# A change to a kernel

A Trainium2 kernel in raw Bass. Each change is traced through the code before it is run; then its result is given, and at the end why.

## The inputs

From the reference program:

~~~python
kernel_name = 'mk_decoder_postln_d1_seqx_r4_22a964'
~~~

The reference program's inputs, by name, type and shape:

~~~text
x: float32 [32, 256, 256]
ctx_1024: float32 [32, 120, 256]
L0_attn_latent_w: float32 [256, 72]
L0_attn_latent_b: float32 [72]
L0_attn_Wd_w: float32 [16, 256, 72]
L0_attn_Wd_b: float32 [16, 72]
L0_attn_out_w: float32 [1152, 256]
L0_attn_out_b: float32 [256]
L0_xattn_Wq: float32 [256, 16, 64]
L0_xattn_Wk: float32 [256, 16, 64]
L0_xattn_Wv: float32 [256, 16, 64]
L0_xattn_Wo: float32 [16, 64, 256]
L0_ffn_gate_w: float32 [16, 256]
L0_ffn_Wg: float32 [16, 512, 256]
L0_ffn_Wu: float32 [16, 512, 256]
L0_ffn_Wd: float32 [16, 256, 512]
L0_ffn_Ws_g: float32 [512, 256]
L0_ffn_Ws_u: float32 [512, 256]
L0_ffn_Ws_d: float32 [256, 512]
~~~

## The kernel

This version passes the check below. Parts that the changes do not touch are left out, as marked.

~~~python
from collections import namedtuple
from contextlib import ExitStack
import numpy as np
import concourse.bass as bass
from concourse import mybir
F32 = mybir.dt.float32
F32R = mybir.dt.float32r
U32 = mybir.dt.uint32
ALU = mybir.AluOpType
ACT = mybir.ActivationFunctionType
AXIS = mybir.AxisListType
P = 128
B, T, C = 32, 256, 256
H, L = 16, 72
S, DH = 120, 64
E, F = 16, 512
CAP = int(T * 2.0 / E)
KC = C // P
TT = T // P
# ... lines 20 to 24 left out
FT = F // P
GB = P // E
NG = B // GB
REST = 2 * L - P
# ... lines 29 to 32 left out
EPS = 1e-5
# ... lines 34 to 36 left out
Later = namedtuple("Later", "own base")
def need(eng, sem, count):
    if not isinstance(count, int) or count > 0:
        if isinstance(sem, Later):
            eng.wait_ge(sem.own, sem.base + count)
        else:
            eng.wait_ge(sem, count)
def need_alone(eng, sem, count, spare):
    need(eng, sem, count)
    if not isinstance(count, int) or count > 0:
        eng.sem_inc(spare, 1)
def upto(J, g, per=1, more=0):
    return J * (BODY * per) + (per * (g + 1) + more)
def upto_seq(J, b, per=1, more=0):
    return J * (SEQS * per) + (per * (b + 1) + more)
def upto_pair(J, pr, per=1, more=0):
    return J * (SEQS // 2 * per) + (per * (pr + 1) + more)
def upto_two(J, b, per=1, more=0):
    return J * (2 * per) + (per * (b + 1) + more)
# ... lines 56 to 61 left out
def two_exists(J, b):
    return not isinstance(J, int) or 0 <= 2 * J + b < B
def over_bodies(eng, body, first, end, after, begin=0):
    for J in range(begin, first):
# ... lines 66 to 69 left out
    for J in range(end, after):
        body(J)
def three(pe, out, stat_hi, stat_lo, mov_hi, mov_lo, start, stop):
    pe.matmul(out, stat_hi, mov_hi, start=start, stop=False, skip_group_check=True)
    pe.matmul(out, stat_hi, mov_lo, start=False, stop=False, skip_group_check=True)
    return pe.matmul(out, stat_lo, mov_hi, start=False, stop=stop, skip_group_check=True)
# ... lines 76 to 80 left out
class Alloc:
# ... lines 82 to 85 left out
    def sb(self, name, shape, dt=F32):
        return self.ctx.enter_context(self.nc.sbuf_tensor(f"{self.tag}_{name}", shape, dt))
# ... lines 88 to 95 left out
def f32(ap):
    return ap.bitcast(F32)
# ... lines 98 to 102 left out
SA_GROUPS = SA_BODY // (2 * NP)
GROUP = 2 * NP
GROUPS = B // 2
def upto_slot(J, g, per=1, more=0):
    return J * (SA_BODY * per) + (per * (g + 1) + more)
def upto_group(J, c, per=1, more=0):
    return J * (SA_GROUPS * per) + (per * (c + 1) + more)
def upto_row(J, c, i, per=1, more=0):
    return J * (2 * SA_GROUPS * per) + (per * (2 * c + i + 1) + more)
def upto_tile(J, t, per=1, more=0):
# ... lines 113 to 128 left out
TILE_MOVES = [sum(moves(piece) for piece in pieces(j)) for j in range(QT)]
def moved(J, t):
    later, t = divmod(t, SA_GROUPS * QT)
    own = [n for k, n in enumerate(TILE_MOVES * SA_GROUPS) if k % 2 == t % 2]
# ... lines 133 to 149 left out
        self.x_in, self.c_in = [al.sem(f"x_in{i}") for i in range(2)], al.sem("c_in")
        self.x1_out = [al.sem(f"x1_out{i}") for i in range(2)]
        self.o_mm, self.o_read = al.sem("sa_o_mm"), al.sem("sa_o_read")
    def flat(self, n):
        return [part[:].rearrange("p k n -> p (k n)") for part in self.w[CROSS[n]]]
def self_attention(nc, al, bank, ident, cross, d):
# ... lines 156 to 171 left out
    with ExitStack() as first:
        first.enter_context(nc.sbuf_tensor("sa_between", [P, (RING + 4) * 2 * 3 * P - 2 * KC * DIRECT * P], F32))
# ... lines 174 to 178 left out
        first.enter_context(nc.sbuf_tensor("sa_below", [P, 4 * RING * T + 2 * TT * C - used], F32))
# ... lines 180 to 183 left out
    x_res = al.sb("x_res", [P, 2, TT, C])
    res = al.sb("res", [P, 2, TT, C])
    x1 = al.sb("x1", [P, 2, TT, C])
    al.sb("behind", [P, 2 * H * C - 4 * RING * T - 3 * 2 * TT * C])
    obias, half = al.sb("obias", [P, C]), al.sb("half", [P, TT])
    stats, meanvar = al.sb("stats", [P, 2, TT, 6]), al.sb("meanvar", [P, 2, TT, 2])
    var_eps, rstd = al.sb("var_eps", [P, 2, TT]), al.sb("rstd", [P, 2, TT])
# ... lines 191 to 205 left out
    xT_in = al.sem("xT_in")
    res_in = [al.sem(f"res_in{i}") for i in range(2)]
    x1_out, o_mm, o_read = cross.x1_out, cross.o_mm, cross.o_read
# ... lines 209 to 220 left out
    st_done, mv_done, ve_done, rstd_done, x1_done = (
        al.sem("st_done"), al.sem("mv_done"), al.sem("ve_done"), al.sem("rstd_done"), al.sem("x1_done"))
    spare_dve, spare_pool, spare_sp = cross.spare["dve"], cross.spare["pool"], cross.spare["sp"]
# ... lines 224 to 238 left out
    READ, STATS, RSTD, X1 = (LAST + OL + 1, LAST + OL + 2), (GROUP + 14, 2 * GROUP + 2), (GROUP + 15, 2 * GROUP + 3), (2 * GROUP + 2, 2 * GROUP + 5)
# ... lines 240 to 258 left out
    def sync(sp):
# ... lines 260 to 272 left out
        for to, name in ((lbias, "lbias"), (hbias, "hbias"), (qbias, "qbias")):
# ... lines 274 to 314 left out
        def slot(J, m):
# ... lines 316 to 334 left out
            if t is not None and group_exists(J, c):
# ... lines 336 to 338 left out
                for h, lo, end, row in pieces(j):
# ... lines 340 to 348 left out
                    if lo < REST:
                        to = min(end, REST)
# ... lines 351 to 727 left out
    done = {"const": Later(const, 8), "xT_in": Later(xT_in, 32 * GROUPS), "res_in": [Later(res_in[i], 16 * GROUPS) for i in range(2)],
# ... lines 729 to 735 left out
def cross_attention(nc, al, bank, ident, weight_of, token_of, first, cross, d):
    al.sb("cross", [P, len(CROSS) * 2 * KC * H * DH])
# ... lines 738 to 753 left out
    half = al.sb("half", [P, TT])
# ... lines 755 to 763 left out
    x_res, res = al.sb("x_res", [P, TT, C]), al.sb("res", [P, TT, C])
    stats, meanvar = al.sb("stats", [P, TT, 6]), al.sb("meanvar", [P, TT, 2])
    var_eps, rstd = al.sb("var_eps", [P, TT]), al.sb("rstd", [P, TT])
# ... lines 767 to 778 left out
    x_in, c_in, res_in = cross.x_in, cross.c_in, al.sem("res_in")
    x2_out, x2T_out, o_mm, o_read, col_done = first.x2_out, first.x2T_out, first.o_mm, first.o_read, first.col_done
# ... lines 781 to 789 left out
    st_done, mv_done, ve_done, rstd_done, x2_done = (
        al.sem("st_done"), al.sem("mv_done"), al.sem("ve_done"), al.sem("rstd_done"), al.sem("x2_done"))
# ... lines 792 to 796 left out
    spare_dve, spare_pool, spare_act, spare_pe, spare_sp = (first.spare[n] for n in ("dve", "pool", "act", "pe", "sp"))
# ... lines 798 to 1038 left out
    def scalar(act):
        def slot(J, m):
# ... lines 1041 to 1051 left out
            if isinstance(J, int) and J == 0 and m == GATE_SPLIT:
                act.wait_ge(gate_in, 16)
                act.activation(gate[:, :, 0], gate_raw[:], ACT.Copy).then_inc(gatehi_done, 1)
            if m % NP in (1, 2) and seq_exists(J, m // NP):
                b, n = m // NP, m % NP - 1
                if isinstance(J, int) and J == 0 and m == 1:
                    act.wait_ge(cross.o_mm, B * NP)
# ... lines 1059 to 1066 left out
            if step_exists(J, g):
# ... lines 1068 to 1070 left out
                act.activation(q_hi[:, r], qk_bank(J, g)[:, 0:T], ACT.Copy).then_inc(qhi_done, 1)
# ... lines 1072 to 1080 left out
            if step_exists(J, g):
# ... lines 1082 to 1084 left out
                act.activation(c_hi[:, r], CX[:, 0:T], ACT.Copy).then_inc(cxhi_done, 1)
            g = m - TL
            if step_exists(J, g):
# ... lines 1088 to 1090 left out
                act.activation(pT_hi[:, r].rearrange("s h t -> s (h t)"), TR[0:S, :], ACT.Copy).then_inc(pThi_done, 1)
            if m % NP == X2T % NP and seq_exists(J, (m - X2T) // NP):
# ... lines 1093 to 1096 left out
                act.activation(x2T[:, 0].rearrange("p k t -> p (k t)"), XT[:], ACT.Copy).then_inc(x2Thi_done, 1)
            if m % NP == GATE % NP and seq_exists(J, (m - GATE) // NP):
# ... lines 1099 to 1101 left out
                act.activation(logits_T[:], GATE_T, ACT.Copy).then_inc(gT_done, 1)
# ... lines 1103 to 1116 left out
            if isinstance(J, int) and J == BODIES and m in W0_HI:
# ... lines 1118 to 1120 left out
                act.activation(first.hi[:, at], first.raw[:, at], ACT.Copy).then_inc(first.hi_done, 1)
            if isinstance(J, int) and J == BODIES and m in W1_HI:
# ... lines 1123 to 1126 left out
                act.activation(first.next_hi[:, at], first.next_raw[:, at], ACT.Copy).then_inc(first.hi_done, 1)
        return slot
    def vector(dve):
        def slot(J, m):
            if m % (2 * NP) == 0 and seq_exists(J, m // NP):
                need(dve, chi_done, upto_pair(J, m // (2 * NP)))
                dve.tensor_tensor(cT_lo[:], cT_raw[:], f32(cT_hi[:]), ALU.subtract).then_inc(clo_done, 1)
            if m % NP == 0 and seq_exists(J, m // NP):
                b = m // NP
                need(dve, xThi_done, upto_seq(J, b))
                dve.tensor_tensor(xT_lo[:, b % 2].rearrange("p k t -> p (k t)"), XT[:],
                                  f32(xT_hi[:, b % 2].rearrange("p k t -> p (k t)")), ALU.subtract).then_inc(xTlo_done, 1)
            if isinstance(J, int) and J == 0 and m == GATE_SPLIT:
                dve.wait_ge(gatehi_done, 1)
                dve.tensor_tensor(gate[:, :, 1], gate_raw[:], f32(gate[:, :, 0]), ALU.subtract).then_inc(gate_done, 1)
            if m % NP in (1, 2) and seq_exists(J, m // NP):
                b, n = m // NP, m % NP - 1
                if isinstance(J, int) and J == 0 and m == 1:
                    dve.wait_ge(cross.o_mm, B * NP)
# ... lines 1146 to 1151 left out
            if m % NP == NORM % NP and seq_exists(J, (m - NORM) // NP):
# ... lines 1153 to 1155 left out
                dve.tensor_tensor(res[:].rearrange("p t c -> p (t c)"), O[:, 0:TT * C],
                                  x_res[:].rearrange("p t c -> p (t c)"), ALU.add).then_inc(o_read, 1)
# ... lines 1158 to 1169 left out
            if step_exists(J, g):
# ... lines 1171 to 1174 left out
                dve.tensor_tensor(q_lo[:, r], qk_bank(J, g)[:, 0:T], f32(q_hi[:, r]), ALU.subtract).then_inc(qlo_done, 1)
# ... lines 1176 to 1182 left out
            if step_exists(J, g):
                r = g % RING
                need(dve, cxhi_done, upto(J, g))
                dve.tensor_tensor(c_lo[:, r], CX[:, 0:T], f32(c_hi[:, r]), ALU.subtract).then_inc(cxlo_done, 1)
            g = m - TL
            if step_exists(J, g):
                r = g % RING
                need(dve, pThi_done, upto(J, g))
                dve.tensor_tensor(pT_lo[:, r].rearrange("s h t -> s (h t)"), TR[0:S, :],
                                  f32(pT_hi[:, r].rearrange("s h t -> s (h t)")), ALU.subtract).then_inc(pTlo_done, 1)
# ... lines 1193 to 1200 left out
            if m % NP == NORM % NP and seq_exists(J, (m - NORM) // NP):
                b = (m - NORM) // NP
                need(dve, o_read, upto_seq(J, b))
                for t in range(TT):
                    dve.bn_stats(stats[:, t], res[:, t]).then_inc(st_done, 1)
                need_alone(dve, st_done, upto_seq(J, b, TT), spare_dve)
                for t in range(TT):
                    dve.bn_aggr(meanvar[:, t], stats[:, t]).then_inc(mv_done, 1)
                need(dve, mv_done, upto_seq(J, b, TT))
                dve.tensor_scalar(var_eps[:], meanvar[:, :, 1], EPS, None, ALU.add).then_inc(ve_done, 1)
            if m % NP == X2T % NP and seq_exists(J, (m - X2T) // NP):
                b = (m - X2T) // NP
                need(dve, x2Thi_done, upto_seq(J, b))
                dve.tensor_tensor(x2T[:, 1].rearrange("p k t -> p (k t)"), XT[:],
                                  f32(x2T[:, 0].rearrange("p k t -> p (k t)")), ALU.subtract).then_inc(x2Tlo_done, 1)
            if m % NP == (GATE + 1) % NP and seq_exists(J, (m - GATE - 1) // NP):
# ... lines 1217 to 1220 left out
                dve.tensor_reduce(logits[:, b % SEQS], LOGITS.rearrange("p (t h e) -> p t e h", h=2, e=E), AXIS.X,
                                  ALU.add).then_inc(g_done, 1)
            u = group_at(J, m, SOFT)
            if u is not None:
# ... lines 1225 to 1228 left out
                dve.tensor_tensor(ex[:], rows_of, bc(best[:]), ALU.subtract).then_inc(soft, 1)
            u = group_at(J, m, SOFT + 1)
            if u is not None:
                need(dve, soft_exp, J + (u + 1))
                dve.tensor_reduce(rows_total[:], ex[:], AXIS.X, ALU.add).then_inc(soft, 1)
# ... lines 1234 to 1273 left out
            if isinstance(J, int) and J == BODIES and m in W0_HI:
# ... lines 1275 to 1277 left out
                dve.tensor_tensor(first.lo[:, at], first.raw[:, at], f32(first.hi[:, at]), ALU.subtract).then_inc(first.lo_done, 1)
            if isinstance(J, int) and J == BODIES and m == W1_DOWN:
                dve.wait_ge(first.hi_done, 6)
                dve.tensor_tensor(first.next_lo[:, WD], first.next_raw[:, WD], f32(first.next_hi[:, WD]),
                                  ALU.subtract).then_inc(first.lo_done, 1)
        return slot
    return Engines(sync, gpsimd, tensor, scalar, vector)
CHUNK = 512
CHUNKS = B * CAP // CHUNK
XBODY = 2 * CHUNKS
# ... lines 1288 to 1327 left out
class FirstExpert:
    def __init__(self, al):
        with ExitStack() as lent:
# ... lines 1331 to 1334 left out
            lent.enter_context(al.nc.sbuf_tensor("first_between", [P, 2 * N_W], F32))
            self.next_hi, self.next_lo = (lent.enter_context(al.nc.sbuf_tensor(f"next_w_{n}", [P, N_W], F32R)) for n in ("hi", "lo"))
        self.x_in = [al.sem(f"first_x_in{i}") for i in range(2)]
# ... lines 1338 to 1341 left out
        self.o_mm, self.o_read, self.col_done = al.sem("ca_o_mm"), al.sem("ca_o_read"), al.sem("col_done")
class ExpertWeights:
    def __init__(self, al, first):
# ... lines 1345 to 1348 left out
        shared = [(n, [P, k, KC * F // k]) for n, k in (("sg", KC), ("su", KC), ("sd", FT))]
# ... lines 1350 to 1353 left out
        self.shared = list(zip(raw, hi, lo))
# ... lines 1355 to 1359 left out
def experts(al, bank, ident, weight_of, token_of, ahead, first, done, d):
# ... lines 1361 to 1365 left out
    act_g = al.sb("act_g", [P, 2, CHUNK])
    hid = al.sb("hid", [P, 2, CHUNK])
    h_hi, h_lo = al.split("h", [P, 2, FT, CHUNK])
    out = al.sb("out", [P, 2, CHUNK // P, C])
    x_in = first.x_in
    added = [al.sem(f"added{i}") for i in range(2)]
    xhi_done, xlo_done = done["qhi_done"], done["ylo_done"]
    tokens_done, to_tokens_done, x_tr = done["x1_done"], done["xres_done"], done["s_mm"]
    spare_pool, spare_act, spare_dve = (first.spare[n] for n in ("pool", "act", "dve"))
    g_mm, u_mm, gelu_done, hid_done = done["pv_mm"], al.sem("u_mm"), done["yhi_done"], al.sem("hid_done")
    hhi_done, hlo_done = al.sem("hhi_done"), al.sem("hlo_done")
    d_mm, act_out, dve_out = done["p_tr"], al.sem("act_out"), al.sem("dve_out")
    DB, GB, UB = bank[2:4], bank[4:6], bank[6:8]
    def xt_bank(J, n):
        return DB if isinstance(J, int) and J == 0 and n < 2 else bank[0:2]
# ... lines 1381 to 1387 stand in the diff
    y = al.sb("y", [P, 2, TT, C])
# ... lines 1389 to 1395 stand in the diff
    SGL, SDL, SNL = 0, 1, 2
    FP = FT // 2
# ... lines 1398 to 1403 stand in the diff
        return not isinstance(J, int) or 0 <= XBODY * J + n < E * CHUNKS
    def added_by(J, n):
        return J * (8 * XBODY * TILES) + 16 * TILES * (n // 2 + 1)
    def of_chunk(J, n):
        if isinstance(J, int) and 0 <= XBODY * J + n < XBODY:
            return (XBODY * J + n) % 2, (XBODY * J + n) // 2
        return n // CHUNKS % 2, n % CHUNKS
    def expert_at(J, n):
        if isinstance(J, int) and 0 <= XBODY * J + n < XBODY:
            return (XBODY * J + n) % 2
# ... lines 1414 to 1418 left out
    GL, DL = 1, 2
# ... lines 1420 to 1430 left out
    def sync(sp):
        def part(J, n, f):
            if f == 0:
                e = n // CHUNKS
                if exists(J, n) and n % CHUNKS == 0 and not (isinstance(J, int) and J == 0):
# ... lines 1436 to 1440 left out
                    if isinstance(J, int) and J == 1:
                        for k, (at, name, inner) in enumerate(((WG, "eg", F), (WU, "eu", F), (WD, "ed", C))):
                            sp.wait_ge(hid_done, FT * e + k + 1)
# ... lines 1444 to 1447 left out
                if isinstance(J, int) and J == 1 and n == 2:
                    sp.wait_ge(first.o_mm, B * NP)
                    for k, ((raw, _, _), name) in enumerate(zip(ahead.shared, ("sg", "su", "sd"))):
                        sp.wait_ge(hid_done, 2 * FT + k + 1)
                        sp.dma_start(raw[:], d[name].rearrange("(k p) n -> p k n", p=P)).then_inc(ahead.shared_in, 16)
        def shared_body(J):
            for i in range(2):
                if two_exists(J, i):
                    need(sp, su_mm, upto_two(J, i - 2, FP))
                    sp.dma_start(f32(sx[:, i].rearrange("p h k t -> p (h k t)")), d["x2T"][J * 2 + i]).then_inc(sx_in[i].own, 16)
                if two_exists(J, i - 2):
# ... lines 1459 to 1477 stand in the diff
            if f != ROWS:
                return
            i, (e, c), new = n % 2, of_chunk(J, n), n % CHUNKS == 0 and not (isinstance(J, int) and J == 0)
            if exists(J, n):
                if new:
                    need_alone(pool, x_tr, n_of(J, (e - 1) * CHUNKS - 1), spare_pool)
                    pool.tensor_copy(tokens[:, e], token_of[:, J * 2 + e]).then_inc(tokens_done.own, 1)
                    need_alone(pool, tokens_done, J * 2 + (e - 1), spare_pool)
                if not (isinstance(J, int) and J == 0 and n < 2):
# ... lines 1487 to 1492 left out
                    for t in range(TILES):
                        j = c * TILES + t
                        pool.indirect_dma_start(x_raw[:, i, t], None, d["x2"].rearrange("b t c -> (b t) c"),
                                                bass.IndirectOffsetOnAxis(ap=of[:, j:j + 1], axis=0)).then_inc(x_in[i], 16)
            m = n - XBODY
            if exists(J, m):
                e, c = of_chunk(J, m)
                new = n % CHUNKS == 0 and not (isinstance(J, int) and J == 1)
                if new:
                    for k in range(2):
                        need_alone(pool, added[k], added_by(J, m - 2 + k), spare_pool)
                    pool.tensor_copy(to_tokens[:, e], token_of[:, J * 2 + (e - 2)]).then_inc(to_tokens_done.own, 1)
                    need_alone(pool, to_tokens_done, J * 2 + (e - 3), spare_pool)
# ... lines 1506 to 1508 left out
                need_alone(pool, added[1 - i], added_by(J, m - 1), spare_pool)
                need_alone(pool, act_out, n_of(J, m), spare_pool)
                need_alone(pool, dve_out, n_of(J, m), spare_pool)
                of = token_of[:, e] if isinstance(J, int) and J == 1 else to_tokens[:, e]
                for t in range(TILES):
                    j = c * TILES + t
                    pool.indirect_dma_start(d["acc"].rearrange("b t c -> (b t) c"),
                                            bass.IndirectOffsetOnAxis(ap=of[:, j:j + 1], axis=0), out[:, i, t], None,
# ... lines 1517 to 1523 stand in the diff
            pool.memset(half[:], -0.5).then_inc(const.own, 1)
            need(pool, const, 1)
            over_bodies(pool, shared_body, 2, B // 2, B // 2 + 2)
        return part, shared
    def tensor(pe):
        def split_done(J, n, part):
            e, _ = of_chunk(J, n)
            if isinstance(J, int) and J * XBODY + n < XBODY:
# ... lines 1532 to 1537 left out
        def part(J, m, f):
            n = m - GL
            if exists(J, n) and f < FT:
# ... lines 1541 to 1544 left out
                if isinstance(J, int) and J == 0 and n == 0 and f == 1:
                    pe.wait_ge(first.o_read, B)
                wg, wu = [(weights(w_hi, e, part, F), weights(w_lo, e, part, F)) for part in (WG, WU)]
                fs = slice(f * P, f * P + P)
                need(pe, gelu_done, n_of(J, n, FT, f - FT - 1))
                for k in range(KC):
                    mm = three(pe, GB[f % 2][:], wg[0][:, k, fs], wg[1][:, k, fs], x_hi[:, i, k], x_lo[:, i, k],
                               k == 0, k == KC - 1)
                mm.then_inc(g_mm.own, 1)
                need(pe, hid_done, n_of(J, n, FT, f - FT - 1))
                for k in range(KC):
                    mm = three(pe, UB[f % 2][:], wu[0][:, k, fs], wu[1][:, k, fs], x_hi[:, i, k], x_lo[:, i, k],
                               k == 0, k == KC - 1)
                mm.then_inc(u_mm, 1)
            if f == ROWS:
                rows(J, m)
# ... lines 1561 to 1566 stand in the diff
                i = n % 2
                if isinstance(J, int) and J == 0 and n == 2:
                    pe.wait_ge(first.col_done, BODIES)
                need(pe, x_in[i], J * (8 * XBODY * TILES) + 16 * TILES * (n // 2 + 1))
                need(pe, xlo_done, n_of(J, n - 1))
                for k in range(KC):
                    for t in range(TILES):
                        mm = pe.transpose(xt_bank(J, n)[k][:, t * P:t * P + P], x_raw[:, i, t, k * P:k * P + P], ident[:])
                mm.then_inc(x_tr.own, 1)
        def down_half(n, second):
            if exists(0, n):
# ... lines 1578 to 1585 left out
                for f in range(FT // 2, FT) if second else range(FT // 2):
                    need(pe, hlo_done, n_of(0, n, FT, f - FT + 1))
                    for t in range(CHUNK // P):
                        ts = slice(t * P, t * P + P)
                        to = DB[t // 2][:, (t % 2) * C:(t % 2) * C + C]
                        mm = three(pe, to, h_hi[:, i, f, ts], h_lo[:, i, f, ts], wd[0][:, f], wd[1][:, f],
                                   f == 0 and t % 2 == 0, f == FT - 1)
                        if f == FT - 1 and t % 2:
                            mm.then_inc(d_mm.own, 1)
        def down(J, n):
            if exists(J, n):
                i, (e, _) = n % 2, of_chunk(J, n)
                split_done(J, n, 1)
                need(pe, hlo_done, n_of(J, n, FT))
                need(pe, act_out, n_of(J, n - 1))
                need(pe, dve_out, n_of(J, n - 1))
                wd = weights(w_hi, e, WD, C), weights(w_lo, e, WD, C)
                for t in range(CHUNK // P):
                    ts = slice(t * P, t * P + P)
                    to = DB[t // 2][:, (t % 2) * C:(t % 2) * C + C]
                    for f in range(FT):
# ... lines 1607 to 1631 stand in the diff
                    if starts(J, b):
                        pe.wait_ge(act_out, ALL)
                    if starts(J, b, 1):
                        pe.wait_ge(dve_out, ALL)
                    need(pe, shlo_done, upto_two(J, b, FP))
# ... lines 1637 to 1646 stand in the diff
    def scalar(act):
        def split(J, e, part):
            at = PARTS[part]
            if part == 0:
                need(act, w_in[e], J * 48 + 48)
                need(act, u_mm, n_of(J, last_use(J, e), FT))
            need(act, d_mm, n_of(J, last_use(J, e) if part else last_use(J, e) - 1, 2))
            act.activation(w_hi[e][:, at], w_raw[e][:, at], ACT.Copy).then_inc(whi_done, 1)
        def part(J, m, f):
# ... lines 1656 to 1660 left out
            if exists(J, n):
                i = n % 2
                if f == 0:
                    need(act, d_mm, n_of(J, n - 2, 2))
                if f < FT:
                    need(act, g_mm, n_of(J, n, FT, f - FT + 1))
                    need(act, hid_done, n_of(J, n, FT, f - FT - 1))
                    act.activation(act_g[:, f % 2], GB[f % 2][:], ACT.Gelu).then_inc(gelu_done.own, 1)
                if 0 < f <= FT:
                    need(act, hid_done, n_of(J, n, FT, f - FT))
                    act.activation(h_hi[:, i, f - 1], hid[:, (f - 1) % 2], ACT.Copy).then_inc(hhi_done, 1)
            if f == ROWS:
                if isinstance(J, int) and J == 1 and m == 3:
                    act.wait_ge(ahead.shared_in, 48)
                    for raw, hi, _ in ahead.shared:
# ... lines 1676 to 1681 stand in the diff
        def rows(J, n):
            if exists(J, n):
                i = n % 2
                need(act, x_tr, n_of(J, n))
                need(act, u_mm, n_of(J, n - 2, FT))
                for k in range(KC):
                    ins = act.activation(x_hi[:, i, k], xt_bank(J, n)[k][:], ACT.Copy)
                ins.then_inc(xhi_done.own, 1)
        def evict(J, n):
            if exists(J, n):
                i, (_, c) = n % 2, of_chunk(J, n)
                if isinstance(J, int) and J == 0 and n == 0:
                    act.wait_ge(first.col_done, BODIES)
                need(act, added[i], added_by(J, n - 2))
                need_alone(act, d_mm, n_of(J, n, 2, -1), spare_act)
                for t in range(2):
                    j = c * TILES + t
# ... lines 1699 to 1724 stand in the diff
    def vector(dve):
        def split(J, e, part):
            at = PARTS[part]
            need(dve, whi_done, split_by(J, e, part))
            dve.tensor_tensor(w_lo[e][:, at], w_raw[e][:, at], f32(w_hi[e][:, at]), ALU.subtract).then_inc(wlo_done, 1)
        def part(J, m, f):
            if f == 0 and splits(J, m):
# ... lines 1732 to 1735 left out
            if exists(J, n):
                i = n % 2
                if f < FT:
                    need(dve, u_mm, n_of(J, n, FT, f - FT + 1))
                    need(dve, gelu_done, n_of(J, n, FT, f - FT + 1))
                    need(dve, hhi_done, n_of(J, n, FT, f - FT - 1))
                    need(dve, hlo_done, n_of(J, n, FT, f - FT - 1))
                    dve.tensor_tensor(hid[:, f % 2], act_g[:, f % 2], UB[f % 2][:], ALU.mult).then_inc(hid_done, 1)
                if 0 < f <= FT:
                    need(dve, hhi_done, n_of(J, n, FT, f - FT))
                    dve.tensor_tensor(h_lo[:, i, f - 1], hid[:, (f - 1) % 2], f32(h_hi[:, i, f - 1]),
                                      ALU.subtract).then_inc(hlo_done, 1)
            if f == ROWS:
                if isinstance(J, int) and J == 1 and m == 3:
                    for k, (raw, hi, lo) in enumerate(ahead.shared):
                        dve.wait_ge(ahead.shared_hi, k + 1)
# ... lines 1752 to 1757 stand in the diff
        def rows(J, n):
            if exists(J, n):
                i = n % 2
                need(dve, xhi_done, n_of(J, n))
                for k in range(KC):
                    ins = dve.tensor_tensor(x_lo[:, i, k], xt_bank(J, n)[k][:], f32(x_hi[:, i, k]), ALU.subtract)
                ins.then_inc(xlo_done.own, 1)
        def evict(J, n):
            if exists(J, n):
                i, (_, c) = n % 2, of_chunk(J, n)
                if isinstance(J, int) and J == 0 and n == 0:
                    dve.wait_ge(first.col_done, BODIES)
                need(dve, added[i], added_by(J, n - 2))
                need_alone(dve, d_mm, n_of(J, n, 2), spare_dve)
                for t in range(2, TILES):
                    j = c * TILES + t
# ... lines 1774 to 1788 stand in the diff
                    need_alone(dve, st_done, upto_two(J, b, TT), spare_dve)
                    for t in range(TT):
                        dve.bn_aggr(meanvar[:, t], stats[:, t]).then_inc(mv_done.own, 1)
# ... lines 1792 to 1815 stand in the diff
                        ins = dve.tensor_scalar(y[:, b % 2, t], res[:, t], meanvar[:, t, 0:1], rstd[:, t:t + 1],
                                                ALU.subtract, ALU.mult)
                    ins.then_inc(y_done.own, 1)
        def shared():
            over_bodies(dve, shared_body, 3, B // 2, B // 2 + 2)
        return part, shared
    return Engines(sync, gpsimd, tensor, scalar, vector)
def program(nc, d):
    with ExitStack() as ctx:
        al = Alloc(nc, ctx, "all")
        bank = [ctx.enter_context(nc.psum_tensor(f"bank{i}", [P, 512], F32)) for i in range(8)]
# ... lines 1827 to 1836 left out
                                   pattern=[[-1, P]], channel_multiplier=1).then_inc(made, 1)
                pool.wait_ge(made, 2)
        whole_program = Alloc(nc, ctx, "whole")
        first = FirstExpert(whole_program)
        with ExitStack() as lent:
            cross = CrossAhead(Alloc(nc, lent, "early", whole_program), first)
# ... lines 1843 to 1848 stand in the diff
            @block.sync
            def _(sp):
                chunk_part, shared = ex.sync(sp)
                whole(sp, sa.sync(sp), ca.sync(sp), chunk_part, SA_BODIES, SA_BODIES, BODIES, BODIES + 1, 2, XBODIES)
                shared()
            @block.gpsimd
            def _(pool):
                chunk_part, shared = ex.gpsimd(pool)
                whole(pool, sa.gpsimd(pool), ca.gpsimd(pool), chunk_part, SA_BODIES, SA_BODIES, BODIES, BODIES + 1, 2, XBODIES + 1)
                shared()
            @block.tensor
            def _(pe):
                chunk_part, shared = ex.tensor(pe)
# ... lines 1862 to 1864 left out
            def _(act):
                chunk_part, shared = ex.scalar(act)
# ... lines 1867 to 1869 left out
            def _(dve):
                chunk_part, shared = ex.vector(dve)
# ... lines 1872 to 1911 left out
~~~

## The check

Each version is built for the chip and then run in the instruction-level simulator with its race detector on. The run must end, and the outputs must be finite and agree with the reference within bounds. A version can fail by a data race, a semaphore race, a deadlock, NaN or inf, wrong values, a read of memory that it has not written, or a refusal by the build. The simulator fills memory that was never written with NaN and refuses most reads of bytes that still belong to an earlier tile.

## Change 1, to the kernel above

~~~diff
--- before.py
+++ after.py
@@ -1381,7 +1381,7 @@
     sg, su, sd = ((hi, lo) for _, hi, lo in ahead.shared)
     half = al.sb("half", [P, TT])
     sx = al.sb("sx", [P, 2, 2, KC, T], F32R)
-    x_res = al.sb("x_res", [P, TT, C])
+    x_res = al.sb("x_res", [P, 2, TT, C])
     res = al.sb("res", [P, TT, C])
     stats, meanvar = al.sb("stats", [P, TT, 6]), al.sb("meanvar", [P, TT, 2])
     var_eps, rstd = al.sb("var_eps", [P, TT]), al.sb("rstd", [P, TT])
@@ -1389,7 +1389,7 @@
     const, shared_lo = done["const"], al.sem("shared_lo")
     sx_in = done["res_in"]
     y_out = [al.sem(f"y_out{i}") for i in range(2)]
-    res_in = done["xT_in"]
+    res_in = done["ca_x_in"]
     sg_mm, su_mm, sgelu_done, shid_done = done["kvT_mm"], done["kv_tr"], done["xhi_done"], done["kvTa_done"]
     shhi_done, shlo_done, sd_mm, o_read = done["kvhi_done"], done["kv_done"], done["q_mm"], done["qlo_done"]
     st_done, mv_done, ve_done, rstd_done, y_done = (done[n] for n in ("st_done", "mv_done", "ve_done", "rstd_done", "inv_done"))
@@ -1398,6 +1398,12 @@
     ALL = E * CHUNKS
     def starts(J, b, n=0):
         return isinstance(J, int) and 2 * J + b == n
+    def before_last(J, m):
+        return isinstance(J, int) and XBODY * J + m - DL == ALL - 1
+    def last_row(J, b):
+        return starts(J, b, B - 1)
+    def sd_bank(J, b, t):
+        return bank[0][:, 0:C] if last_row(J, b) and t else DB[b % 2][:, t * C:t * C + C]
     def n_of(J, n, per=1, more=0):
         return J * (XBODY * per) + (per * (n + 1) + more)
     def exists(J, n):
@@ -1459,19 +1465,24 @@
                     if starts(J, i - 2):
                         for k in range(2):
                             sp.wait_ge(added[k], 16 * TILES * ALL // 2)
-                    need(sp, o_read, upto_two(J, i - 3))
-                    sp.dma_start(x_res[:], d["acc"][J * 2 + (i - 2)].rearrange("(t p) c -> p t c", p=P)).then_inc(res_in.own, 16)
+                    need(sp, o_read, upto_two(J, i - 4))
+                    sp.dma_start(x_res[:, i % 2], d["acc"][J * 2 + (i - 2)].rearrange("(t p) c -> p t c", p=P)).then_inc(res_in[i % 2].own, 16)
                 if two_exists(J, i - 4):
                     k = i % 2
-                    need(sp, y_done, upto_two(J, i - 4))
-                    sp.dma_start(d["out"][J * 2 + (i - 4)].rearrange("(t p) c -> p t c", p=P), y[:, k]).then_inc(y_out[k], 16)
+                    if last_row(J, i - 4):
+                        for t in range(TT):
+                            need(sp, y_done, upto_two(J, i - 4, 1, t))
+                            sp.dma_start(d["out"][J * 2 + (i - 4)][t * P:(t + 1) * P], y[:, k, t]).then_inc(y_out[k], 16)
+                    else:
+                        need(sp, y_done, upto_two(J, i - 4))
+                        sp.dma_start(d["out"][J * 2 + (i - 4)].rearrange("(t p) c -> p t c", p=P), y[:, k]).then_inc(y_out[k], 16)
         def shared():
             for i in range(2):
                 sp.wait_ge(first.x2_out[i], 32 * (B // 2))
             sp.wait_ge(first.x2T_out, 16 * B)
             over_bodies(sp, shared_body, 2, B // 2, B // 2 + 2)
             for i in range(2):
-                sp.wait_ge(y_out[i], 16 * (B // 2))
+                sp.wait_ge(y_out[i], 16 * (B // 2 + (i == (B - 1) % 2)))
         return part, shared
     def gpsimd(pool):
         def part(J, n, f):
@@ -1517,7 +1528,11 @@
                                             compute_op=ALU.add).then_inc(added[i], 16)
         def shared_body(J):
             for m in range(2):
-                if two_exists(J, m - SNL):
+                if last_row(J, m - SNL):
+                    for t in range(TT):
+                        need(pool, ve_done, upto_two(J, m - SNL, 1, t))
+                        pool.tensor_tensor(rstd[:, t:t + 1], var_eps[:, t:t + 1], half[:, t:t + 1], ALU.pow).then_inc(rstd_done.own, 1)
+                elif two_exists(J, m - SNL):
                     need(pool, ve_done, upto_two(J, m - SNL))
                     pool.tensor_tensor(rstd[:], var_eps[:], half[:], ALU.pow).then_inc(rstd_done.own, 1)
         def shared():
@@ -1561,6 +1576,8 @@
             if f in (DOWN, DOWN_END) and isinstance(J, int) and J == 0:
                 down_half(downs(J, m), f == DOWN_END)
             elif f == DOWN:
+                if before_last(J, m):
+                    shared_up(0, 0)
                 down(J, downs(J, m))
         def rows(J, n):
             if exists(J, n):
@@ -1607,25 +1624,27 @@
                         mm = three(pe, to, h_hi[:, i, f, ts], h_lo[:, i, f, ts], wd[0][:, f], wd[1][:, f], f == 0, f == FT - 1)
                     if t % 2:
                         mm.then_inc(d_mm.own, 1)
+        def shared_up(J, b):
+            i = b % 2
+            if starts(J, b):
+                pe.wait_ge(shared_lo, len(ahead.shared))
+                need(pe, gelu_done, ALL * FT)
+                pe.wait_ge(hid_done, ALL * FT)
+            need(pe, sx_in[i], J * 16 + 16 * (b // 2 + 1))
+            for fp in range(FP):
+                for to, w, read, mmd in ((GB[fp], sg, sgelu_done, sg_mm), (UB[fp], su, shid_done, su_mm)):
+                    need(pe, read, upto_two(J, b - 1, FP, fp - FP + 1))
+                    for f in range(2):
+                        fs = slice((2 * fp + f) * P, (2 * fp + f + 1) * P)
+                        for k in range(KC):
+                            mm = three(pe, to[:, f * T:f * T + T], w[0][:, k, fs], w[1][:, k, fs], sx[:, i, 0, k], sx[:, i, 1, k],
+                                       k == 0, k == KC - 1)
+                    mm.then_inc(mmd.own, 1)
         def shared_body(J):
             for m in range(2):
                 b = m - SGL
-                if two_exists(J, b):
-                    i = b % 2
-                    if starts(J, b):
-                        pe.wait_ge(shared_lo, len(ahead.shared))
-                        need(pe, gelu_done, ALL * FT)
-                        pe.wait_ge(hid_done, ALL * FT)
-                    need(pe, sx_in[i], J * 16 + 16 * (b // 2 + 1))
-                    for fp in range(FP):
-                        for to, w, read, mmd in ((GB[fp], sg, sgelu_done, sg_mm), (UB[fp], su, shid_done, su_mm)):
-                            need(pe, read, upto_two(J, b - 1, FP, fp - FP + 1))
-                            for f in range(2):
-                                fs = slice((2 * fp + f) * P, (2 * fp + f + 1) * P)
-                                for k in range(KC):
-                                    mm = three(pe, to[:, f * T:f * T + T], w[0][:, k, fs], w[1][:, k, fs], sx[:, i, 0, k], sx[:, i, 1, k],
-                                               k == 0, k == KC - 1)
-                            mm.then_inc(mmd.own, 1)
+                if two_exists(J, b) and not starts(J, b):
+                    shared_up(J, b)
                 b = m - SDL
                 if two_exists(J, b):
                     i = b % 2
@@ -1637,10 +1656,11 @@
                     need(pe, o_read, upto_two(J, b - 2))
                     for t in range(TT):
                         ts = slice(t * P, t * P + P)
-                        to = DB[i][:, t * C:t * C + C]
+                        to = sd_bank(J, b, t)
                         for f in range(FT):
                             mm = three(pe, to, h_hi[:, i, f, ts], h_lo[:, i, f, ts], sd[0][:, f], sd[1][:, f], f == 0, f == FT - 1)
-                    mm.then_inc(sd_mm.own, 1)
+                        if t == TT - 1 or last_row(J, b):
+                            mm.then_inc(sd_mm.own, 1)
         def shared():
             over_bodies(pe, shared_body, 2, B // 2, B // 2 + 2)
         return part, shared
@@ -1676,6 +1696,8 @@
                         act.activation(hi[:], raw[:], ACT.Copy).then_inc(ahead.shared_hi, 1)
                 rows(J, m)
             if f == EVICT:
+                if before_last(J, m):
+                    shared_up(0, 0)
                 evict(J, downs(J, m))
                 if splits(J, m) and down_late(J, m):
                     split(J, m // CHUNKS, 1)
@@ -1699,26 +1721,28 @@
                     ins = act.activation(out[:, i, t], DB[0][:, t * C:t * C + C], ACT.Copy,
                                          scale=weight_of[:, expert_at(J, n), j:j + 1])
                 ins.then_inc(act_out, 1)
+        def shared_up(J, b):
+            i = b % 2
+            if starts(J, b):
+                act.wait_ge(hid_done, ALL * FT)
+            for fp in range(FP):
+                need(act, sg_mm, upto_two(J, b, FP, fp - FP + 1))
+                need(act, shid_done, upto_two(J, b - 1, FP, fp - FP + 1))
+                act.activation(act_g[:, fp], GB[fp][:], ACT.Gelu).then_inc(sgelu_done.own, 1)
+            if starts(J, b):
+                need(act, d_mm, 2 * (ALL - 1))
+            if starts(J, b, 1):
+                need(act, d_mm, 2 * ALL)
+            need(act, sd_mm, upto_two(J, b - 2))
+            for fp in range(FP):
+                need(act, shid_done, upto_two(J, b, FP, fp - FP + 1))
+                act.activation(h_hi[:, i, 2 * fp:2 * fp + 2, 0:T], hid[:, fp].rearrange("p (f t) -> p f t", t=T),
+                               ACT.Copy).then_inc(shhi_done.own, 1)
         def shared_body(J):
             for m in range(2):
                 b = m - SGL
-                if two_exists(J, b):
-                    i = b % 2
-                    if starts(J, b):
-                        act.wait_ge(hid_done, ALL * FT)
-                    for fp in range(FP):
-                        need(act, sg_mm, upto_two(J, b, FP, fp - FP + 1))
-                        need(act, shid_done, upto_two(J, b - 1, FP, fp - FP + 1))
-                        act.activation(act_g[:, fp], GB[fp][:], ACT.Gelu).then_inc(sgelu_done.own, 1)
-                    if starts(J, b):
-                        need(act, d_mm, 2 * (ALL - 1))
-                    if starts(J, b, 1):
-                        need(act, d_mm, 2 * ALL)
-                    need(act, sd_mm, upto_two(J, b - 2))
-                    for fp in range(FP):
-                        need(act, shid_done, upto_two(J, b, FP, fp - FP + 1))
-                        act.activation(h_hi[:, i, 2 * fp:2 * fp + 2, 0:T], hid[:, fp].rearrange("p (f t) -> p f t", t=T),
-                                       ACT.Copy).then_inc(shhi_done.own, 1)
+                if two_exists(J, b) and not starts(J, b):
+                    shared_up(J, b)
         def shared():
             over_bodies(act, shared_body, 2, B // 2, B // 2 + 2)
         return part, shared
@@ -1752,6 +1776,8 @@
                         dve.tensor_tensor(lo[:], raw[:], f32(hi[:]), ALU.subtract).then_inc(shared_lo, 1)
                 rows(J, m)
             if f == EVICT:
+                if before_last(J, m):
+                    shared_up(0, 0)
                 evict(J, downs(J, m))
                 if splits(J, m) and down_late(J, m):
                     split(J, m // CHUNKS, 1)
@@ -1774,15 +1800,45 @@
                     ins = dve.tensor_scalar(out[:, i, t], DB[1][:, (t - 2) * C:(t - 1) * C], weight_of[:, expert_at(J, n), j:j + 1],
                                             None, ALU.mult)
                 ins.then_inc(dve_out, 1)
+        def shared_up(J, b):
+            i = b % 2
+            if starts(J, b):
+                dve.wait_ge(hhi_done, ALL * FT)
+                dve.wait_ge(hlo_done, ALL * FT)
+            need(dve, sd_mm, upto_two(J, b - 2))
+            for fp in range(FP):
+                need(dve, su_mm, upto_two(J, b, FP, fp - FP + 1))
+                need(dve, sgelu_done, upto_two(J, b, FP, fp - FP + 1))
+                need(dve, shhi_done, upto_two(J, b - 1, FP, fp - FP + 1))
+                need(dve, shlo_done, upto_two(J, b - 1, FP, fp - FP + 1))
+                dve.tensor_tensor(hid[:, fp], act_g[:, fp], UB[fp][:], ALU.mult).then_inc(shid_done.own, 1)
+            for fp in range(FP):
+                need(dve, shhi_done, upto_two(J, b, FP, fp - FP + 1))
+                dve.tensor_tensor(h_lo[:, i, 2 * fp:2 * fp + 2, 0:T], hid[:, fp].rearrange("p (f t) -> p f t", t=T),
+                                  f32(h_hi[:, i, 2 * fp:2 * fp + 2, 0:T]), ALU.subtract).then_inc(shlo_done.own, 1)
+        def last_stats(J, b):
+            need(dve, res_in[b % 2], J * 16 + 16 * (b // 2 + 1))
+            need(dve, y_done, upto_two(J, b - 1))
+            for t in range(TT):
+                need(dve, sd_mm, upto_two(J, b, 1, t))
+                dve.tensor_tensor(res[:, t], sd_bank(J, b, t), x_res[:, b % 2, t], ALU.add).then_inc(o_read.own, 1)
+                need(dve, o_read, upto_two(J, b, 1, t))
+                dve.bn_stats(stats[:, t], res[:, t]).then_inc(st_done.own, 1)
+                need_alone(dve, st_done, upto_two(J, b - 1, TT, t + 1), spare_dve)
+                dve.bn_aggr(meanvar[:, t], stats[:, t]).then_inc(mv_done.own, 1)
+                need(dve, mv_done, upto_two(J, b - 1, TT, t + 1))
+                dve.tensor_scalar(var_eps[:, t:t + 1], meanvar[:, t, 1:2], EPS, None, ALU.add).then_inc(ve_done.own, 1)
         def shared_body(J):
             for m in range(2):
                 b = m - SNL
-                if two_exists(J, b):
+                if last_row(J, b):
+                    last_stats(J, b)
+                elif two_exists(J, b):
                     need(dve, sd_mm, upto_two(J, b))
-                    need(dve, res_in, J * 32 + 16 * (b + 1))
+                    need(dve, res_in[b % 2], J * 16 + 16 * (b // 2 + 1))
                     need(dve, y_done, upto_two(J, b - 1))
                     dve.tensor_tensor(res[:].rearrange("p t c -> p (t c)"), DB[b % 2][:],
-                                      x_res[:].rearrange("p t c -> p (t c)"), ALU.add).then_inc(o_read.own, 1)
+                                      x_res[:, b % 2].rearrange("p t c -> p (t c)"), ALU.add).then_inc(o_read.own, 1)
                     need(dve, o_read, upto_two(J, b))
                     for t in range(TT):
                         dve.bn_stats(stats[:, t], res[:, t]).then_inc(st_done.own, 1)
@@ -1792,24 +1848,16 @@
                     need(dve, mv_done, upto_two(J, b, TT))
                     dve.tensor_scalar(var_eps[:], meanvar[:, :, 1], EPS, None, ALU.add).then_inc(ve_done.own, 1)
                 b = m - SGL
-                if two_exists(J, b):
-                    i = b % 2
-                    if starts(J, b):
-                        dve.wait_ge(hhi_done, ALL * FT)
-                        dve.wait_ge(hlo_done, ALL * FT)
-                    need(dve, sd_mm, upto_two(J, b - 2))
-                    for fp in range(FP):
-                        need(dve, su_mm, upto_two(J, b, FP, fp - FP + 1))
-                        need(dve, sgelu_done, upto_two(J, b, FP, fp - FP + 1))
-                        need(dve, shhi_done, upto_two(J, b - 1, FP, fp - FP + 1))
-                        need(dve, shlo_done, upto_two(J, b - 1, FP, fp - FP + 1))
-                        dve.tensor_tensor(hid[:, fp], act_g[:, fp], UB[fp][:], ALU.mult).then_inc(shid_done.own, 1)
-                    for fp in range(FP):
-                        need(dve, shhi_done, upto_two(J, b, FP, fp - FP + 1))
-                        dve.tensor_tensor(h_lo[:, i, 2 * fp:2 * fp + 2, 0:T], hid[:, fp].rearrange("p (f t) -> p f t", t=T),
-                                          f32(h_hi[:, i, 2 * fp:2 * fp + 2, 0:T]), ALU.subtract).then_inc(shlo_done.own, 1)
+                if two_exists(J, b) and not starts(J, b):
+                    shared_up(J, b)
                 b = m - SNL
-                if two_exists(J, b):
+                if last_row(J, b):
+                    need(dve, y_out[b % 2], J * 16 + 16 * (b // 2))
+                    for t in range(TT):
+                        need(dve, rstd_done, upto_two(J, b, 1, t))
+                        dve.tensor_scalar(y[:, b % 2, t], res[:, t], meanvar[:, t, 0:1], rstd[:, t:t + 1],
+                                          ALU.subtract, ALU.mult).then_inc(y_done.own, 1)
+                elif two_exists(J, b):
                     need(dve, rstd_done, upto_two(J, b))
                     need(dve, y_out[b % 2], J * 16 + 16 * (b // 2))
                     for t in range(TT):
@@ -1843,6 +1891,7 @@
             with ExitStack() as sa_lent:
                 sa, done = self_attention(nc, Alloc(nc, sa_lent, "sa", whole_program), bank, ident, cross, d)
             ca = cross_attention(nc, Alloc(nc, lent, "ca", whole_program), bank, ident, weight_of, token_of, first, cross, d)
+        done["ca_x_in"] = [Later(x_in, 16 * (B // 2)) for x_in in cross.x_in]
         ahead = ExpertWeights(Alloc(nc, ctx, "ahead", whole_program), first)
         ex = experts(Alloc(nc, ctx, "ex", whole_program), bank, ident, weight_of, token_of, ahead, first, done, d)
         with nc.Block() as block:
~~~

### Trace

**1. The hunks in order.**
- `x_res` gains a slot dimension, +2 KiB per partition.
- `res_in` changes from `done["xT_in"]` to the list `done["ca_x_in"]`.
- New helpers `before_last`, `last_row` and `sd_bank` (`bank[0]` for the last row, t=1).
- SP: `x_res` loads go to slot `i % 2` on a semaphore per parity, with the `o_read` lag one row longer. The last row's output becomes two DMAs, and the final `y_out` count changes.
- Pool: the last row's `rstd` is made per t.
- PE: `shared_up(0, 0)` runs before the last `down`. The last row's down splits over banks, with `sd_mm` per t.
- ACT and DVE: `shared_up(0, 0)` runs before the last `evict`.
- DVE: `last_stats`, and the last row's `y` per t.
- `program`: `done["ca_x_in"]` is a pair of `Later` with base `16 * (B // 2)`.

**2. When does `before_last` fire?** CAP = 32, CHUNKS = 32·32/512 = 2, XBODY = 4, ALL = 32. `XBODY * J + m - DL == ALL - 1` gives 4J+m = 33, so J=8, m=1. J=8 is past XBODIES = 8, so it is a Python int if `whole` peels like `over_bodies`; `whole` and `downs` are left out. With `DL = 2` this is the trip of down(31). Gate work has `n = m - GL`, so chunk 31's gate ran at 4J+m = 32, one m earlier. At m=1, n is 32 and `exists` is false, so no gate work stands beside the moved block.

**3. Can PE stall in the early block?** It waits for `shared_lo` 3 (produced at J=1, m=3), `gelu_done` 128 and `hid_done` 128 (produced by ACT and DVE at m=0), and `sx_in[0]` 16. SP issues that load first in its `shared_body(0)`, where the `su_mm` wait is upto_two(0,-2,2) = -2 and is skipped. SP's preceding waits are on x2 and x2T stores, finished long before. The read waits for b=0 are fp-1 ≤ 0 and are skipped. PE therefore passes on to down(31), which needs `act_out` and `dve_out` 31; evict(30) was at m=0. No cycle on PE.

**4. ACT and DVE in the early block.** ACT: two gelus after `sg_mm`, then `d_mm` 2·31 = 62, then `shid_done`. Count 62 is met by down(30), issued before PE's early block, so it does not depend on down(31). DVE: `hhi_done`/`hlo_done` 128, `su_mm`, `sgelu_done`, then `shhi_done`. ACT's gelus precede its wait for `shid_done`, and DVE's multiplies precede its wait for `shhi_done`. Both then reach evict(31), which waits for `d_mm` 63 and 64 from PE. No ring of waits forms.

**5. Does the early block overwrite live data?** down(31) still has to read `h_hi[:, 1]` and `h_lo[:, 1]`. Row 0 writes i=0, last read by down(30). ACT has `need(act, d_mm, 2 * (ALL - 1))`; DVE's `h_lo[:, 0]` write follows `shhi_done`, which follows that wait. `act_g` is guarded by `hid_done` 128 and `hid` by `hhi_done` and `hlo_done` 128. GB and UB are banks 4–7, whose last readers are covered by `gelu_done` and `hid_done`; down(31) uses DB, banks 2 and 3. These are disjoint.

**6. Is row 0 done twice or lost?** Each body has `two_exists(J, b) and not starts(J, b)`; `starts` holds only at J=0, b=0. Row 0's up runs once. Row 1's up at J=0, m=1 waits on `sgelu_done` fp+1, which row 0 supplied; ACT's `starts(J, b, 1)` wait for `d_mm` 64 protects slot 1. Row 0's down keeps the `act_out` ALL wait, and row 1's the `dve_out` ALL wait.

**7. `x_res` slots.** Loads of row r = 2J+i-2 wait for `o_read` ≥ 2J+i-3 = r-1, so row r-2 has been added out of that slot. First: r=0, skipped. Middle: J=8, i=0, r=14 needs 13, which means rows 0..12. Last: J=16, i=1, r=31 needs 30. DVE waits J·16+16(b//2+1); with b = -2 or -1 this is 16J, and parity has received J loads by then (row 31: 256 = 16 loads). The next load on a parity follows an add that waited for the previous one, so two transfers never share a count. The Trainium skill's DMA page warns that two in-flight DMAs on one semaphore let a wait pass early; the split by parity avoids that.

**8. The base of `ca_x_in`.** `Later(x_in, 16 * (B // 2))` assumes one 16-count load per sequence on alternating semaphores, 256 each. The loads in `cross_attention` are left out. A different count would free the wait early or block it for ever. The semaphore's scope: `CrossAhead` gets `whole_program` as its fourth Alloc argument, as `sa` does, whose semaphores already outlive it. New increments come after SP's wait on `x2_out` totals, which depend on use of all those inputs.

**9. Last row on PE.** `last_row` needs 2J+b = 31. PE has b=m-1: J=16, m=0, an int in the tail. `o_read` wait = 32-2 = 30, row 29, so DB[1] is free. t=0 goes to DB[1], t=1 to `bank[0][:, 0:C]`. DVE reads DB[1] for t=0 while PE writes bank 0. Does that collide? The Trainium skill's PSUM page makes a collision a matter of the same bank and quadrant; these banks differ. Bank 0's former readers, the row splits, precede the chunk results that PE has waited for (`hhi_done` and `hlo_done` chains). `f == 0` starts the group there.

**10. Last row's counts.** J=16, b=-1. `sd_mm`, `o_read`, `ve_done` and `rstd_done` each stand at 31 before it; waits are 32+t, increments one per t. `st_done` and `mv_done` stand at 62; the waits upto_two(J,b-1,2,t+1) are 64-2+t+1 = 63+t. All agree. `res`, `stats`, `meanvar` and `var_eps` are rewritten after `y_done` 31, which follows Pool's row-30 `rstd`; Pool's overwrite of `rstd` follows `ve_done` 32, after that same point. Each DVE dependence inside a t has its own wait.

**11. Output.** `y` slot 1 needs `y_out[1]` 256-16 = 240: rows 1..29, fifteen stores. SP issues row 29's store at J=16, i=1, after loading row 31, whose wait of 30 is met earlier. Row 31 is stored at J=17, i=1: waits 34-2+t = 32+t, matching `y_done` increments to 33. Shapes: `d["out"][31][t*P:(t+1)*P]` is 128×256 and `y[:, 1, t]` is 128×256. The final wait is 16·17 on slot 1, equal to 15+2 stores; slot 0 is 16·16.

**12. Operands and space.** Pool's `pow` takes `[P,1]` SBUF slices; DVE's add takes one PSUM and one SBUF input. The space total cannot be formed; growth is 2 KiB. Buffers after `x_res` shift, but are first written in the shared phase.

**13. Weighing.** The printed counts all close. The riskiest new access is ACT's write of `h_hi[:, 0]` ahead of down(31), closed by `need(act, d_mm, 2 * (ALL - 1))` with the slot parity. What remains is the unseen base of `x_in`, the unseen `downs`, and space. A pass is expected.

Verdict before the run: it passes the check (chance of passing: 85 in 100).

### Result

The version passed the check.

## Why change 1 passed

A near version failed with a data race:

~~~text
PsumBankConflict: PSUM bank conflict (core 0): DVE READ(bank3) and the earlier PE WRITE(bank3) both use PSUM bank 3, partitions 0-31, and nothing orders them: the earlier instruction is PE instruction #22642 and engine DVE is only synchronized with PE instructions through #22630.
Prior Instruction I-33150 :  PE Matmult out=[dt.float32@bank3_set+256:[[512, 128], [1, 256]]] in=[dt.float32r@ahead_sd_hi_set+768:[[1024, 128], [1, 256]], dt.float32r@ex_h_lo_set+3712:[[4096, 128], [1, 128]]] start_tensor_calc=False stop_tensor_calc=True tile_size=(128, 128) tile_position=(0, 0)  update:S[sa_q_mm]++1
[cut]
~~~

From that version to this one:

~~~diff
--- before.py
+++ after.py
@@ -1403,4 +1403,6 @@
     def last_row(J, b):
         return starts(J, b, B - 1)
+    def sd_bank(J, b, t):
+        return bank[0][:, 0:C] if last_row(J, b) and t else DB[b % 2][:, t * C:t * C + C]
     def n_of(J, n, per=1, more=0):
         return J * (XBODY * per) + (per * (n + 1) + more)
@@ -1655,5 +1657,5 @@
                     for t in range(TT):
                         ts = slice(t * P, t * P + P)
-                        to = DB[i][:, t * C:t * C + C]
+                        to = sd_bank(J, b, t)
                         for f in range(FT):
                             mm = three(pe, to, h_hi[:, i, f, ts], h_lo[:, i, f, ts], sd[0][:, f], sd[1][:, f], f == 0, f == FT - 1)
@@ -1820,5 +1822,5 @@
             for t in range(TT):
                 need(dve, sd_mm, upto_two(J, b, 1, t))
-                dve.tensor_tensor(res[:, t], DB[b % 2][:, t * C:t * C + C], x_res[:, b % 2, t], ALU.add).then_inc(o_read.own, 1)
+                dve.tensor_tensor(res[:, t], sd_bank(J, b, t), x_res[:, b % 2, t], ALU.add).then_inc(o_read.own, 1)
                 need(dve, o_read, upto_two(J, b, 1, t))
                 dve.bn_stats(stats[:, t], res[:, t]).then_inc(st_done.own, 1)
~~~

The easiest place to break is row 31. There PE increments `sd_mm` once per half, so DVE may add half 0 while PE still multiplies half 1.

In the near version both halves went to `DB[i]`, which is bank 3. PE wrote columns 256 onward for t=1 while DVE read the t=0 half. The message names that PE matmul: output `bank3_set+256`, update `S[sa_q_mm]`, instruction #22642. DVE is ordered only through #22630. The gap of 12 is one half, FT = 4 steps of three matmuls, so #22630 is likely the last matmul of t=0 and DVE's wait is the one for 32.

`return bank[0][:, 0:C] if last_row(J, b) and t else ...` sends half 1 to bank 0, and PE and `last_stats` both use it. Bank 3 then gets no PE write after the increment that DVE waits for. DVE's read of bank 0 waits for 33. Other rows keep a single increment after both halves.

The message gives the rule of bank and partitions. The PSUM page agrees: disjoint columns of one bank × quadrant still collide.

The moved `shared_up(0, 0)` holds because `need(act, d_mm, 2 * (ALL - 1))` orders the slot 0 writes after down(30), while down(31) reads slot 1.

The trace in hindsight. The forecast was right. Step 9 decided it: it found t=0 in `DB[1]`, t=1 in bank 0, and asked about the collision by bank and quadrant. The final ranking put the early `h_hi[:, 0]` write first instead, though the near run shows the bank choice was the live risk.

Steps 2 and 8 rested on left-out lines: `whole`, `downs` and the loads behind `16 * (B // 2)`. Step 12 could not form the space total. The pass settles that the build has room, and that in the simulator the waits on the `ca_x_in` base are met without a reported race or wrong result. Chip behaviour of this version is not run.

To carry over. When one completion increment is split so that a reader may start on the first half of a PSUM result, check that the half still being written by PE lies in another bank (or quadrant), not merely in other columns.
